# A change to a kernel

A Trainium2 kernel in raw Bass. Each change is traced through the code before it is run; then its result is given, and at the end why.

## The inputs

From the reference program:

~~~python
kernel_name = 'mk_perceiver_d2_seqx_r8_18cf1c'
~~~

The reference program's inputs, by name, type and shape:

~~~text
x: float32 [1, 64, 256]
ctx_512: float32 [1, 6272, 64]
L0_xattn_Wq: float32 [256, 256]
L0_xattn_Wkv_expand: float32 [512, 64]
L0_xattn_Wout: float32 [256, 256]
L0_attn_gamma: float32 [256]
L0_attn_beta: float32 [256]
L0_attn_W_in: float32 [1024, 256]
L0_attn_W_out: float32 [256, 512]
L0_attn_dt: float32 [512]
L0_ffn_Wg: float32 [8, 256, 256]
L0_ffn_Wu: float32 [8, 256, 256]
L0_ffn_Wd: float32 [8, 256, 256]
L0_ffn_Ga: float32 [2, 256, 64]
L0_ffn_Gb: float32 [2, 64, 256]
L0_ffn_Ua: float32 [2, 256, 64]
L0_ffn_Ub: float32 [2, 64, 256]
L0_ffn_Da: float32 [2, 256, 64]
L0_ffn_Db: float32 [2, 64, 256]
L0_ffn_Wr: float32 [256, 8]
L0_ffn_temperature: float32 [1]
L1_xattn_Wq: float32 [2048, 256]
L1_xattn_w_kc_q: float32 [16, 128, 192]
L1_xattn_w_kc_kv: float32 [16, 128, 64]
L1_xattn_W_qr: float32 [16, 192, 64]
L1_xattn_W_kr: float32 [16, 64, 64]
L1_xattn_Wo: float32 [256, 2048]
L1_attn_W_attn: float32 [256, 768]
L1_attn_b_attn: float32 [768]
L1_attn_W_proj: float32 [256, 256]
L1_attn_b_proj: float32 [256]
L1_ffn_router_w: float32 [32, 256]
L1_ffn_w_gate: float32 [32, 256, 96]
L1_ffn_w_up: float32 [32, 256, 96]
L1_ffn_w_down: float32 [32, 96, 256]
~~~

## The kernel

This version passes the check below. Parts that the changes do not touch are left out, as marked.

~~~python
from contextlib import ExitStack
import math
import numpy as np
import concourse.bass as bass
from concourse import mybir
F32 = mybir.dt.float32
F32R = mybir.dt.float32r
BF16 = mybir.dt.bfloat16
ALU = mybir.AluOpType
ACT = mybir.ActivationFunctionType
AX = mybir.AxisListType.X
P = 128
S = 64
D = 256
# ... lines 15 to 20 left out
C_E, C_F, C_R, C_LORA = 8, 256, 64, 2
# ... lines 22 to 24 left out
CTX, L = 6272, 64
NT = CTX // P
X_H, X_K, X_CQ, X_R = 16, 128, 192, 64
# ... lines 28 to 30 left out
GRP = 2
GH = X_H // GRP
GQ = GH * S
QT = GQ // P
KGROUPS = -(-NT // 4)
# ... lines 36 to 38 left out
BANK = 512
C_ID, C_ADDA, C_CAPA, C_ADDE, C_CAPE, C_PAR, C_BLKA, C_BLKE, C_ROPE, C_ONE, C_NH = (
    0, 128, 192, 256, 320, 384, 386, 394, 410, 666, 667)
C_N = 672
def constants():
# ... lines 44 to 47 left out
    seen = col[None, :] <= row[:, None]
# ... lines 49 to 59 left out
    for n, t in enumerate((cos[:, :X_HALF], cos[:, X_HALF:], sin[:, :X_HALF], sin[:, X_HALF:])):
# ... lines 61 to 74 left out
QHK_BANK = (6, 7, 4)
QBIG_BANK = (2, 3)
QWIDE_BANK = (3, 2)
Q_BANK = (2, 4)
FOLD_BANK = (4, 3, 6, 3)
FOLD_OPS = 2
ROPE_TILES = (slice(0, 25), slice(25, 49))
UNIT_GROUP = (0, 0, 1)
UNIT_FIRST = (0, 16, 0)
UNIT_TILES = (16, 33, 49)
UNIT_BASE = (0, 16, 49, 98)
UNITS = 3
SLICE = (512, 470, 484)
MAX_BASE = (0, 16, 52, 104)
ACC_BANK = (0, 4, 0)
SCORE_BANK = (1, 2, 3)
# ... lines 91 to 97 stand in the diff
MAX_ROW_BANK = (4, 7, 7)
MAX_EARLY = 2
MAX_STEPS = (7, 15)
OUT_BANK = (((7, 0), (7, 1), (4, 0), (4, 1)),) * 2 + (((6, 0), (7, 0), (2, 0), (3, 0)),)
SUM_BANK = 1
QUERIES_STEP = 2
JOIN_STEP, JOIN_TILE = 2, 44
ROW_STEP, DEN_STEP, OUT_STEP = 1, 7, 11
def key_slices(u):
    first, end = UNIT_FIRST[u] * P, (UNIT_FIRST[u] + UNIT_TILES[u]) * P
    return [(a, min(a + SLICE[u], end)) for a in range(first, end, SLICE[u])]
def maxes_at(u, k):
    if u + 1 >= UNITS:
        return range(0)
    early = 0 if u else MAX_EARLY
    steps, total = MAX_STEPS[u], MAX_BASE[u + 2] - MAX_BASE[u + 1] - early
# ... lines 114 to 135 left out
def build(nc, dram, out):
    with ExitStack() as ctx:
# ... lines 138 to 140 left out
        def at(name, col, shape, dtype=F32):
            assert col + math.prod(shape[1:]) <= width, name
            return nc.alloc_sbuf_tensor_at(name, shape, dtype, offset=base + 4 * col)
# ... lines 144 to 148 left out
        R6 = 32896
        R7 = 36200
        R8 = 42472
        R9 = 46056
        R10 = 49128
        VEC = R10 + C_N + 3 * D + 2 * P
        WORK = VEC + 512
# ... lines 156 to 162 left out
        q_wide = at("q_wide", R1 + 5120, [X_HALF, 2, GH, S])
# ... lines 164 to 166 left out
        x_kckv = at("x_kckv", R2 + 7168, [P, X_H, L])
        l1_down = at("l1_down", R2, [P, F_PAIRS * F_CH, 2, D])
        x_wo = at("x_wo", R3, [P, X_H, D])
        att_a = dict(kbd=at("kbd_a", R4, [P, DC, 8, S]), sc=at("sc_a", R4 + 1024, [P, 8, S]),
                     pt=at("pt_a", R4 + 1536, [P, 4, P]))
        x_qk = at("x_qk", R4, [X_HALF, 2, X_H, L])
        e_w = at("e_w", R4, [P, DC, 3 * D])
        e_wp = at("e_wp", R4 + 1536, [P, DC, D])
        turned = at("turned", R5, [P, NT, L])
        a_wq = at("a_wq", R5 + 3136, [P, DC, D])
        a_wkv = at("a_wkv", R5 + 3648, [L, 2 * D])
        a_wo = at("a_wo", R5 + 4160, [P, DC, D])
        a_ctx = at("a_ctx", R5 + 4672, [L, 2, S])
        dt_row = at("dt_row", R5 + 4800, [P, B_INNER])
        keys = at("keys", R5, [P, CTX], F32R)
        att_e = dict(kbd=at("kbd_e", R5, [P, DC, 16, S]), sc=at("sc_e", R5 + 2048, [P, 16, S]),
# ... lines 183 to 189 stand in the diff
        q_hh = at("q_hh", R8, [P, X_H * S], F32R)
        q_lm = at("q_lm", R8 + 1024, [P, X_H * S], F32R)
        q_lm0 = at("q_lm0", R8 + 2048, [P, GQ], F32R)
        probs = at("probs", R1 + 8192, [P, PROBS, GQ])
        x_wqr = at("x_wqr", R8, [P, X_H // 2, X_CQ])
        x_wkr = at("x_wkr", R8 + 1536, [P, X_H // 2, L])
        lora_in = at("lora_in", R8 + 2048, [P, DC, C_LORA, 2, C_R])
        lora_mid = at("lora_mid", R8 + 2560, [P, DC, C_LORA, C_R])
        lora_out = at("lora_out", R8 + 2816, [P, 3, D])
        c_mid = at("c_mid", R8, [P, 4, C_F])
        c_midT = at("c_midT", R8 + 1024, [P, 4, 2, P])
# ... lines 201 to 207 stand in the diff
        q_max_pad = at("q_max_pad", R9 + 2480, [P, L + 2 * QT], F32R)
        w_diff = at("w_diff", R9 + 2432, [P, QT])
        w_old = at("w_old", R9 + 2440, [P, QT])
        d_inv = at("d_inv", R9 + 2456, [P, UNITS, QT])
        f_wr = at("f_wr", R9 + 2640, [P, DC, F_E])
        e_bv = at("e_bv", R9 + 2704, [P, D])
        cst = at("cst", R10, [P, C_N])
        res = at("res", R10 + C_N, [S, D])
        nrm = at("nrm", R10 + C_N + D, [S, D])
        nrm2 = at("nrm2", R10 + C_N + 2 * D, [S, D])
        e_bp = at("e_bp", R10 + C_N + 2 * D, [S, D])
        xT = at("xT", R10 + C_N + 3 * D, [P, DC, 2, S])
        vec = at("vec", VEC, [P, 512])
        b_clip = at("b_clip", WORK, [P, 8, S])
        b_sig = at("b_sig", WORK + 512, [P, 8, S])
        b_z = at("b_z", WORK + 1024, [P, 4, S])
        den_dve = [at("den_dve0", WORK, [P, GQ]), at("den_dve1", R8 + 2560, [P, GQ]), at("den_dve2", R9 + 1896, [P, GQ])]
# ... lines 225 to 229 left out
        sel = at("sel", WORK, [P, 1 + QT, S])
        out_sb = at("out_sb", R8 + 2560, [P, QT, D])
        oT = at("oT", WORK + 1536, [P, P])
        ident_r = at("ident_r", WORK + 1664, [P, P], F32R)
        warm_data = at("warm_data", R6 + 3240, [P, P], BF16)
        ident = cst[:, C_ID:C_ID + P]
        q_max_split = q_max_pad[:, L:L + 2 * QT].rearrange("p (j n) -> p j n", n=2)
        rope_q = cst[0:X_HALF, C_ROPE:C_ROPE + 4 * S].rearrange("p (n s) -> p n s", n=4)
        used = [0]
        def cols(w, rows=P):
# ... lines 240 to 257 left out
        minus_half = cols(1, S)
        f_exp, f_left, w_f = cols(F_E), cols(F_E), cols(F_E // 2)
        f_shift = cols(1)
        ps = ctx.enter_context(nc.psum_tensor("ps", [P, 8 * BANK], F32))
        def bank(b, n=BANK, start=0, rows=slice(0, P)):
            return ps[rows, b * BANK + start:b * BANK + start + n]
# ... lines 264 to 266 left out
        def ev(name):
            if name not in sems:
                sems[name] = ctx.enter_context(nc.semaphore(name))
            return sems[name]
# ... lines 271 to 288 left out
        def _(sp):
            def load(name, dst, src):
                sp.dma_start(dst, src).then_inc(ev("ld_" + name), 16)
            load("x", res[:, :], dram["x"])
# ... lines 293 to 295 left out
            for part, at_t in enumerate(ROPE_TILES):
                load(f"ctx{part}", ctx_sb[:, at_t, :], dram["ctx"][:, at_t, :])
                load(f"rope{part}", rope_sb[:, :, at_t, :], dram["rope"][:, :, at_t, :])
# ... lines 299 to 314 left out
            load("wo", x_wo[:, 0:GH, :], dram["x_wo"][:, 0:GH, :])
            load("wq", x_wq[:, :, :], dram["x_wq"])
            load("kcq", x_kcq[:, :, :], dram["x_kcq"])
            load("wo_late", x_wo[:, GH:X_H, :], dram["x_wo"][:, GH:X_H, :])
# ... lines 319 to 347 left out
                sp.wait_ge(ev(name), n)
            load("fgu_late", l1_gu[:, 1, GU_EARLY:F_E // 2, :], dram["f_gu"][:, 1, GU_EARLY:F_E // 2, :])
            sp.wait_ge(ev("result"), 1)
            sp.dma_start(out, res[:, :]).then_inc(ev("stored"), 16)
            sp.wait_ge(ev("stored"), 16)
        @block.gpsimd
        def _(pool):
            def norm_scale(t):
                n = 2 if t == "b" else 1
                pool.wait_ge(ev("variance"), variances(t))
                pool.tensor_tensor(rstd[:, 0:n], var_eps[:, 0:n], minus_half.broadcast_to([S, n]),
                                   ALU.pow).then_inc(ev("rstd"), 1)
            def shift_first_half(t):
                sc, half = att[t]["sc"], att[t]["nh"] // 2
                pool.wait_ge(ev("att_max"), ATTENTIONS.index(t) + 1)
# ... lines 363 to 371 stand in the diff
            loaded(pool, "ctx0")
            loaded(pool, "rope0")
            pool.tensor_tensor(kv[:, at_t, 0:L].rearrange("p t (f e) -> p t f e", e=2),
                               ctx_sb[:, at_t, :].rearrange("p t (f e) -> p t f e", e=2),
                               rope_sb[:, 1, at_t, :].unsqueeze(3).broadcast_to([P, at_t.stop, L // 2, 2]),
                               ALU.mult).then_inc(ev("rope_cos"), 1)
# ... lines 378 to 384 stand in the diff
                pool.wait_ge(ev("probs"), UNIT_BASE[u] + t + 1)
                if not any(not summed_on_dve(u, w) for w in range(t)):
                    if u == 2:
                        pool.wait_ge(ev("den_joined"), 1)
                    pool.tensor_copy(acc, probs[:, (UNIT_BASE[u] + t) % PROBS, :]).then_inc(ev(done), 1)
                else:
                    pool.wait_ge(ev(done), n - 1)
                    pool.tensor_tensor(acc, acc, probs[:, (UNIT_BASE[u] + t) % PROBS, :],
# ... lines 393 to 405 stand in the diff
                pool.tensor_tensor(dst[:, hs, :], q_wide[:, half, :, :],
                                   rope_q[:, k, :].unsqueeze(1).broadcast_to([X_HALF, GH, S]),
                                   ALU.mult).then_inc(ev("q_rot_pool"), 1)
            pool.wait_ge(ev("q_rot_pool"), 4)
            pool.tensor_tensor(q_lo[:, hs, :], q_lo[:, hs, :], q_hi_sin[:, hs, :],
                               ALU.subtract).then_inc(ev("q_roped"), 1)
            pool.tensor_tensor(q_hi[:, hs, :], q_hi[:, hs, :], q_lo_sin[:, hs, :],
                               ALU.add).then_inc(ev("q_roped"), 1)
            for u in range(UNITS):
                for t in range(UNIT_TILES[u]):
                    if not summed_on_dve(u, t):
                        sum_probs(u, t)
            norm_scale("e")
            shift_first_half("e")
            norm_scale("f")
        @block.scalar
        def _(act):
# ... lines 423 to 428 left out
            def probs_turned(t):
                pairs = att[t]["nh"] // 2
                for u in range(2):
                    act.wait_ge(ev(t + "_probsT_psum"), u + 1)
                    act.activation(att[t]["pt"][:, u * pairs // 2:(u + 1) * pairs // 2, :],
                                   bank(6 + u, pairs // 2 * P).rearrange("p (j q) -> p j q", j=pairs // 2),
                                   ACT.Copy).then_inc(ev(t + "_probsT"), 1)
# ... lines 436 to 439 left out
            act.activation(ident_r[:, :], ident, ACT.Copy).then_inc(ev("ident_r"), 1)
            act.wait_ge(ev("a_q_psum"), 1)
            act.activation(qT, bank(3, DC * S).rearrange("p (c s) -> p c s", c=DC), ACT.Copy,
# ... lines 443 to 450 left out
            def keys_folded(n):
                act.wait_ge(ev("qk_fold_psum"), n + 1)
                act.activation(x_qk[:, n // 2, 8 * (n % 2):8 * (n % 2) + 8, :],
                               bank(QK_BANK[n], rows=slice(0, X_HALF)).rearrange("p (h d) -> p h d", h=8),
                               ACT.Copy).then_inc(ev("qk_fold"), 1)
# ... lines 456 to 465 left out
            act.preload_act_table(ACT.Exp)
            act.wait_ge(ev("c_dist"), 1)
            act.activation(w_zone, dist, ACT.Exp, scale=-1.0 / 0.1).then_inc(ev("c_exp"), 1)
            act.activation(fallback[:, 0:C_E], dist, ACT.Exp, scale=-1.0 / 0.3).then_inc(ev("c_exp"), 1)
            act.preload_act_table(ACT.Silu)
            act.wait_ge(ev("qk_fold_psum"), 4)
            for j in range(C_E // 2):
                if j == C_LORA_PAIR:
                    act.wait_ge(ev("lora_x_psum"), 1)
                    act.activation(lora_x[:, :, :], bank(6, 2 * S).rearrange("p (q s) -> p q s", q=2),
                                   ACT.Copy).then_inc(ev("lora_x"), 1)
                act.wait_ge(ev("c_gu"), j + 1)
                act.activation(c_mid[:, j, :], bank(2 + j, C_F), ACT.Silu).then_inc(ev("c_silu"), 1)
                if j == 2:
                    act.wait_ge(ev("c_midT_psum"), 1)
# ... lines 481 to 498 stand in the diff
                heads = x_wo[:, 4 * n:4 * n + 4, :].rearrange("p (c e) d -> p c e d", e=2)
                for e in range(2):
                    src = bank(FOLD_BANK[n], rows=slice(e * L, e * L + L)).rearrange("p (c d) -> p c d", c=2)
                    act.activation(heads[e * L:e * L + L, :, e, :], src, ACT.Copy).then_inc(ev("wo_fold"), 1)
            def queries_back(n):
                h, nh = ((0, 4), (4, 4), (8, 8))[n]
                act.wait_ge(ev("qhk_psum"), n + 1)
                act.activation(qhk[:, h:h + nh, :], bank(QHK_BANK[n], nh * S).rearrange("p (h s) -> p h s", h=nh),
                               ACT.Copy).then_inc(ev("qhk"), 1)
            def queries_high(g):
                q, at_q = bank(Q_BANK[g], GQ, rows=slice(0, L)), slice(g * GQ, (g + 1) * GQ)
                act.wait_ge(ev("q_psum"), g + 1)
                act.activation(q_hh[0:L, at_q], q, ACT.Copy).then_inc(ev("q_high"), 1)
                if g:
                    act.wait_ge(ev("q_high"), g + 1)
                    act.activation(q_hh[L:2 * L, at_q], q_hh[0:L, at_q].bitcast(F32),
                                   ACT.Copy).then_inc(ev("q_high_twice"), 1)
            act.wait_ge(ev("c_midT_psum"), 2)
            act.activation(c_midT[:, 2, :, :], bank(MID_BANK[2], 2 * P, MID_AT[2]).rearrange("p (f q) -> p f q", f=2),
                           ACT.Copy).then_inc(ev("c_midT"), 1)
# ... lines 519 to 528 stand in the diff
                    queries_back(0)
                if n == 3:
                    queries_back(1)
                if n == 5:
                    output_weights(2)
                if n == 6:
                    queries_high(0)
                if n == 9:
                    output_weights(3)
            act.wait_ge(ev("qwide_psum"), 1)
            for half in range(2):
                act.activation(q_wide[:, half, :, :],
                               bank(QWIDE_BANK[half], rows=slice(0, X_HALF)).rearrange("p (h s) -> p h s", h=GH),
                               ACT.Copy).then_inc(ev("q_wide"), 1)
            def exp_scores(u, t):
                n = UNIT_BASE[u] + t
# ... lines 545 to 550 left out
            for u in range(UNITS):
                for t in range(UNIT_TILES[u]):
# ... lines 553 to 555 left out
                    if u == 1 and t == 3:
                        act.wait_ge(ev("weighted"), UNIT_BASE[1])
                        act.activation(ctx_un[:, 0, :], bank(ACC_BANK[0], GQ), ACT.Copy).then_inc(ev("ctx_un"), 1)
# ... lines 559 to 562 left out
            for half in range(2):
                at_h = slice(half * GQ // 2, (half + 1) * GQ // 2)
                act.activation(ctx_un[:, 2, at_h], bank(ACC_BANK[2], GQ // 2, half * GQ // 2),
                               ACT.Copy).then_inc(ev("ctx_un"), 1)
            for j in (0, 2):
                act.wait_ge(ev("d_out"), QT + j + 1)
                b, at_b = OUT_BANK[UNITS - 1][j]
                act.activation(out_sb[:, j, :], bank(b, D, at_b * D), ACT.Copy).then_inc(ev("ctx_un"), 1)
# ... lines 571 to 587 left out
        def _(dve):
            def norm(t, src, dst, meanwhile=None):
                link(dve, dve.bn_stats(stats, src))
                link(dve, dve.bn_aggr(mean_var, stats))
                dve.tensor_scalar(var_eps[:, 0:1], mean_var[:, 1:2], EPS, None, ALU.add).then_inc(ev("variance"), 1)
                if meanwhile:
                    meanwhile()
                dve.wait_ge(ev("rstd"), 1 + NORMS.index(t))
                dve.tensor_scalar(dst, src, mean_var[:, 0:1], rstd[:, 0:1], ALU.subtract,
                                  ALU.mult).then_inc(ev("norm"), 1)
            def centre(src, dst):
                link(dve, dve.bn_stats(stats, src))
                link(dve, dve.bn_aggr(mean_var, stats))
                dve.tensor_scalar(dst, src, mean_var[:, 0:1], None, ALU.subtract).then_inc(ev("norm"), 1)
# ... lines 602 to 606 left out
            def norm_b():
                link(dve, dve.bn_stats(stats, res[:, :]))
# ... lines 609 to 613 left out
                dve.tensor_scalar(nrm2[:, :], res[:, :], mean_var[:, 0:1], rstd[:, 1:2], ALU.subtract,
                                  ALU.mult).then_inc(ev("norm_b2"), 1)
                dve.tensor_scalar(nrm[:, :], res[:, :], mean_var[:, 0:1], rstd[:, 0:1], ALU.subtract,
                                  ALU.mult).then_inc(ev("norm"), 1)
            lh = L // 2
            sin = rope_sb[:, 0, :, :]
            def rope_sin(part, hi):
                a, b = (lh, 0) if hi else (0, lh)
                at_t = ROPE_TILES[part]
                n = at_t.stop - at_t.start
                loaded(dve, f"ctx{part}")
                loaded(dve, f"rope{part}")
                dve.tensor_tensor(
                    turned[:, at_t, a:a + lh].rearrange("p t (f e) -> p t f e", e=2),
                    ctx_sb[:, at_t, b:b + lh].rearrange("p t (f e) -> p t f e", e=2),
                    sin[:, at_t, a // 2:a // 2 + lh // 2].unsqueeze(3).broadcast_to([P, n, lh // 2, 2]),
                    ALU.mult).then_inc(ev("rope_sin"), 1)
            cos_done = []
            def rope_cos(hi):
                at_t, at_f = ROPE_TILES[1], slice(lh, L) if hi else slice(0, lh)
                n = at_t.stop - at_t.start
                return mark(dve.tensor_tensor(kv[:, at_t, at_f].rearrange("p t (f e) -> p t f e", e=2),
                                  ctx_sb[:, at_t, at_f].rearrange("p t (f e) -> p t f e", e=2),
                                  rope_sb[:, 1, at_t, at_f.start // 2:at_f.stop // 2].unsqueeze(3).broadcast_to(
                                      [P, n, lh // 2, 2]), ALU.mult))
            def rope_sum(part, hi):
                at_t, at_f = ROPE_TILES[part], slice(lh, L) if hi else slice(0, lh)
# ... lines 641 to 645 left out
                dve.tensor_tensor(kv[:, at_t, at_f], kv[:, at_t, at_f], turned[:, at_t, at_f],
                                  ALU.add if hi else ALU.subtract).then_inc(ev("roped"), 1)
# ... lines 648 to 674 left out
            def softmax(t):
# ... lines 676 to 682 left out
                scores = ps[:, 4 * BANK:4 * BANK + nh * S].rearrange("p (h k) -> p h k", h=nh)
                for u, hs in enumerate(halves):
# ... lines 685 to 688 left out
                    else:
                        link(dve, dve.tensor_tensor(scores[:, hs, :], scores[:, hs, :], cap, ALU.min))
                        link(dve, dve.tensor_reduce(row_max[:, hs], scores[:, hs, :], AX, ALU.max))
                        dve.tensor_tensor(sc[:, hs, :], scores[:, hs, :], each(row_max, hs),
                                          ALU.subtract).then_inc(ev("att_shifted_dve"), 1)
                value_blocks(t)
                for u, hs in enumerate(halves):
# ... lines 696 to 705 left out
            def add_columns(b):
                for half in range(2):
                    at_h = slice(half * P, (half + 1) * P)
                    ins = dve.tensor_tensor(res[:, at_h], half_columns(b, half), res[:, at_h], ALU.add)
# ... lines 710 to 712 left out
            def add_halves(done, count, b, last):
                dve.wait_ge(ev(done), count)
                link(dve, dve.tensor_tensor(res[:, :], bank(b, D, rows=slice(0, S)), res[:, :], ALU.add))
                ins = dve.tensor_tensor(res[:, :], bank(b, D, rows=slice(S, 2 * S)), res[:, :], ALU.add)
# ... lines 717 to 722 left out
            norm("a", res[:, :], nrm[:, :])
# ... lines 724 to 740 left out
            dve.wait_ge(ev("norm"), 1 + NORMS.index("b"))
            link(dve, dve.tensor_tensor(res[:, :], res[:, :], nrm[:, :], ALU.add))
# ... lines 743 to 764 left out
            norm("c", res[:, :], nrm[:, :])
# ... lines 766 to 769 left out
            link(dve, dve.tensor_scalar(dist, inh, GOLDEN_CENTER, None, ALU.subtract))
# ... lines 771 to 789 left out
                                               accum_out=w_sum))
            link(dve, dve.tensor_scalar(w_sum, w_sum, 1e-8, None, ALU.max))
            link(dve, dve.reciprocal(w_sum, w_sum))
            for half in range(2):
                r = slice(half * S, half * S + S)
                link(dve, dve.tensor_scalar(w_c[r, :], w_zone.rearrange("p (j e) -> p e j", e=2)[r, half, :],
                                            w_sum[r, :], None, ALU.mult))
            for j in range(C_E // 2):
                dve.wait_ge(ev("c_silu"), j + 1)
                dve.scalar_tensor_tensor(c_mid[:, j, :], c_mid[:, j, :], w_c[:, C_PAIR[j]:C_PAIR[j] + 1],
                                         bank(2 + j, C_F, C_F),
                                         ALU.mult, ALU.mult).then_inc(ev("c_mid"), 1)
                if j in (1, 2):
                    cos_done.append(rope_cos(j - 1))
            dve.wait_ge(ev("c_midT_psum"), 2)
            dve.tensor_copy(c_midT[:, 3, :, :], bank(MID_BANK[3], 2 * P, MID_AT[3]).rearrange(
# ... lines 806 to 818 stand in the diff
                def tab(k):
                    return rope_q[:, k, :].unsqueeze(1).broadcast_to([X_HALF, nh, S])
                lo, hi = (bank(QBIG_BANK[part], nh * S, k * nh * S, rows=slice(0, X_HALF)).rearrange(
                    "p (h s) -> p h s", h=nh) for k in range(2))
                dve.wait_ge(ev("qbig_psum"), part + 1)
                dve.tensor_tensor(q_lo[:, hs, :], lo, tab(0), ALU.mult).then_inc(ev("q_rot"), 1)
                dve.tensor_tensor(q_hi[:, hs, :], hi, tab(1), ALU.mult).then_inc(ev("q_rot"), 1)
                dve.tensor_tensor(q_hi_sin[:, hs, :], hi, tab(2), ALU.mult).then_inc(ev("q_rot"), 1)
                dve.tensor_tensor(q_lo_sin[:, hs, :], lo, tab(3), ALU.mult).then_inc(ev("q_rot"), 1)
                dve.wait_ge(ev("q_rot"), 4 * part + 4)
                dve.tensor_tensor(q_lo[:, hs, :], q_lo[:, hs, :], q_hi_sin[:, hs, :],
                                  ALU.subtract).then_inc(ev("q_roped"), 1)
                dve.tensor_tensor(q_hi[:, hs, :], q_hi[:, hs, :], q_lo_sin[:, hs, :],
                                  ALU.add).then_inc(ev("q_roped"), 1)
            def queries_low(g, dst):
                at_q = slice(g * GQ, (g + 1) * GQ)
# ... lines 835 to 854 stand in the diff
                a, b = key_slices(u)[k]
                if u == 1:
                    k += len(key_slices(0))
                dve.wait_ge(ev("max_scores"), n + 1)
                dve.tensor_reduce(key_max[:, UNIT_GROUP[u], j, k:k + 1], bank(MAX_BANK[n % 3], b - a), AX,
                                  ALU.max).then_inc(ev("key_max"), 1)
            def sum_probs(u, t):
                done, n = sums_done(u, t)
                acc = bank(DEN_ACC_BANK[u], GQ) if u else den_dve[0][:, :]
                if u == 2 and t == JOIN_TILE:
                    name, m = sums_done(u, last_sum(u, False))
                    dve.wait_ge(ev(name), m)
                    dve.wait_ge(ev(done), n - 1)
                    link(dve, dve.tensor_tensor(acc, acc, den_pool[u][:, :], ALU.add))
                dve.wait_ge(ev("probs"), UNIT_BASE[u] + t + 1)
# ... lines 870 to 878 left out
            def largest(u):
                seen = (len(key_slices(0)), 13, 13)[u]
                top_q = bank(MAX_ROW_BANK[u], QT)
# ... lines 882 to 885 left out
                if u == 1:
                    dve.tensor_tensor(w_diff[:, :], q_max0[:, :], top_q, ALU.subtract).then_inc(ev("w_diff"), 1)
                link(dve, dve.tensor_scalar(q_max_split[:, :, 0], top_q, -1.0, None, ALU.mult))
                dve.scalar_tensor_tensor(q_max_split[:, :, 1], top_q, -1.0, q_max_split[:, :, 0].bitcast(F32),
                                         ALU.mult, ALU.subtract).then_inc(ev("q_max"), 1)
# ... lines 891 to 908 left out
                link(dve, dve.tensor_tensor(ctx_un[:, 0, :], row, ctx_un[:, 0, :], ALU.mult))
                dve.wait_ge(ev("weighted"), UNIT_BASE[2])
                dve.tensor_tensor(ctx_un[:, 1, :], bank(ACC_BANK[1], GQ), ctx_un[:, 0, :], ALU.add).then_inc(
                    ev("ctx_joined"), 1)
            def add_output(u):
                for j in range(QT):
                    dve.wait_ge(ev("d_out"), (j | 1) + 1)
                    b, at_b = OUT_BANK[u][j]
                    out_j = bank(b, D, at_b * D)
                    if j == 0:
                        ins = dve.tensor_scalar(d_acc[:, :], out_j, d_inv[:, u, j:j + 1], None, ALU.mult)
                    else:
                        ins = dve.scalar_tensor_tensor(d_acc[:, :], out_j, d_inv[:, u, j:j + 1], d_acc[:, :],
                                                       ALU.mult, ALU.add)
                    ins.then_inc(ev("d_added"), 1)
# ... lines 924 to 931 stand in the diff
            for m in range(1, MAX_EARLY):
                maximum(1, m)
            for u in range(UNITS):
                steps = (UNIT_TILES[u] + 1) // 2
                for k in range(steps):
                    for m in maxes_at(u, k):
                        maximum(u + 1, m)
                    if u + 1 < UNITS and k == MAX_STEPS[u] - 1:
                        largest(u + 1)
                    if u == 0 and k == steps - 1:
                        queries_low(1, q_lm[0:L, GQ:2 * GQ])
                    for t in range(max(2 * k - 2, 0), 2 * k):
                        if summed_on_dve(u, t):
                            sum_probs(u, t)
                    if u + 1 < UNITS and k == steps - 1:
# ... lines 947 to 952 left out
                    if u == 2 and k == DEN_STEP + 1:
                        dve.wait_ge(ev("den_cols"), 1)
                        link(dve, dve.reciprocal(d_inv[:, 1, :], bank(DEN_BANK[1], QT, QT)))
                    if u == 2 and k == OUT_STEP + 1:
                        add_output(1)
                        for half in range(2):
                            link(dve, dve.tensor_tensor(res[:, :], res[:, :], d_acc[half * S:half * S + S, :], ALU.add))
                        link(dve, dve.tensor_tensor(sel[:, 0, :], ident[:, 0:S], ident[:, S:2 * S], ALU.add))
# ... lines 961 to 964 left out
            link(dve, dve.reciprocal(d_inv[:, 2, :], bank(DEN_BANK[2], QT, 2 * QT)))
            dve.tensor_tensor(sel[:, 1:1 + QT, :], sel[:, 0, :].unsqueeze(1).broadcast_to([P, QT, S]),
                              d_inv[:, 2, :].unsqueeze(2).broadcast_to([P, QT, S]), ALU.mult).then_inc(ev("d_added"), 1)
            for j in (1, 3):
                dve.wait_ge(ev("d_out"), QT + j + 1)
                b, at_b = OUT_BANK[UNITS - 1][j]
                dve.tensor_copy(out_sb[:, j, :], bank(b, D, at_b * D)).then_inc(ev("d_added"), 1)
            dve.wait_ge(ev("d_out"), 2 * QT + 1)
            link(dve, add_columns(SUM_BANK))
            norm("e", res[:, :], nrm[:, :])
            loaded(dve, "small")
            link(dve, dve.tensor_tensor(res[:, :], res[:, :], e_bp[:, :], ALU.add))
# ... lines 977 to 984 left out
            centre(res[:, :], nrm[:, :])
# ... lines 986 to 1017 left out
        def _(pe):
            def keep_warm(n, b):
                for _ in range(n):
                    pe.matmul(bank(b), warm_data[:, :], warm_data[:, :].unsqueeze(1).broadcast_to([P, BANK // P, P]),
                              start=True, stop=True)
            def turn_x(t, src, norm, b=0, warm=(0, 7)):
                if norm == "b":
                    pe.wait_ge(ev("norm_b2"), 1)
                else:
                    pe.wait_ge(ev("norm"), 1 + NORMS.index(norm))
                for c in range(DC):
                    ins = pe.transpose(bank(b, S, c * S), src[:, c * P:(c + 1) * P], ident[0:S, 0:S])
                ins.then_inc(ev("xT_psum"), 1)
                keep_warm(*warm)
            def mask_scores(t):
                add = cst[:, att[t]["add"]:att[t]["add"] + S].unsqueeze(1).broadcast_to([P, BANK // S, S])
                for k in range(att[t]["nh"] * S // BANK):
                    pe.matmul(bank(4 + k), ident, add, start=True, stop=False)
            def small_attention(t):
# ... lines 1037 to 1040 left out
                for k in range(nh * S // BANK):
                    pe.wait_ge(ev(t + "_kbd"), DC * (k + 1))
                    hs = slice(k * BANK // S, (k + 1) * BANK // S)
# ... lines 1044 to 1057 left out
                for u in range(2):
                    pe.wait_ge(ev(t + "_exp"), u + 1)
                    for j in range(u * pairs // 2, (u + 1) * pairs // 2):
                        ins = pe.transpose(bank(6 + u, P, (j % (pairs // 2)) * P), sc[:, j * P:(j + 1) * P], ident)
# ... lines 1062 to 1073 left out
                pe.transpose(bank(1, P), oT[:, :], ident).then_inc(ev("att_oT_psum"), 1)
# ... lines 1075 to 1096 left out
            turn_x("a", nrm, "a")
# ... lines 1098 to 1136 left out
            turn_x("c", nrm, "c", warm=(W["c_xT"], 1))
# ... lines 1138 to 1142 left out
            def turn_c(n):
                for j in range(2 * n, 2 * n + 2):
                    pe.wait_ge(ev("c_mid"), j + 1)
                    for f in range(2):
                        ins = pe.transpose(bank(MID_BANK[j], P, MID_AT[j] + f * P), c_mid[:, j, f * P:(f + 1) * P], ident)
# ... lines 1148 to 1150 left out
            for j in range(C_E // 2):
# ... lines 1152 to 1159 left out
                    ins.then_inc(ev("lora_x_psum"), 1)
                if j == C_E // 4:
                    loaded(pe, "cgu")
                for d in range(DC):
                    for e in range(2):
                        ins = pe.matmul(bank(2 + j, rows=slice(e * S, e * S + S)), xT[:, d, 0, :],
                                        l0_gu[:, d, 2 * j + e, :], start=(d == 0),
                                        stop=(d == DC - 1 and j != C_LORA_PAIR))
                if j == C_LORA_PAIR:
                    pe.wait_ge(ev("lora_x"), 1)
                    for q in range(2):
                        for e in range(C_LORA):
                            r = slice(e * C_R, (e + 1) * C_R)
                            ins = pe.matmul(bank(2 + j, C_F, q * C_F, rows=slice(e * S, e * S + S)), lora_x[r, q, :],
                                            lora_out[r, q, :], start=False, stop=(q == 1))
                ins.then_inc(ev("c_gu"), 1)
# ... lines 1176 to 1191 stand in the diff
                        pe.matmul(bank(C_SUM_BANK, D, rows=slice(e * S, e * S + S)), c_midT[:, j, f, e * S:e * S + S],
                                  l0_down[:, f, 2 * j + e, :], start=(j + f == 0), stop=False)
            loaded(pe, "cdown")
            pe.wait_ge(ev("c_midT"), 1)
            down_c(0)
            down_c(1)
            turn_c(1)
            turn_keys(0)
            pe.wait_ge(ev("c_midT"), 2)
            for f in range(2):
                for e in range(C_LORA):
                    ins = pe.matmul(bank(7, S, rows=slice(e * C_R, (e + 1) * C_R)), lora_mid[:, f, e, :],
                                    c_midT[:, C_LORA_PAIR, f, e * S:e * S + S], start=(f == 0), stop=(f == 1))
            ins.then_inc(ev("lora_m_psum"), 1)
            down_c(2)
            pe.wait_ge(ev("c_midT_dve"), 1)
# ... lines 1208 to 1227 left out
            turn_x("d", nrm, "d", 5, warm=(2, 7))
# ... lines 1229 to 1236 left out
            def wide_part(part):
                pe.wait_ge(ev("qhk"), part + 1)
                for h in range(GH // 2):
                    for half in range(2):
                        ins = pe.matmul(bank(QBIG_BANK[part], S, (half * GH // 2 + h) * S, rows=slice(0, X_HALF)),
                                        x_kcq[:, part * GH // 2 + h, half * X_HALF:(half + 1) * X_HALF],
                                        qhk[:, part * GH // 2 + h, :], start=True, stop=True)
                ins.then_inc(ev("qbig_psum"), 1)
            def first_query(h):
                for d in range(DC):
                    ins = pe.matmul(bank(QHK_BANK[2], S, h % GH * S), x_wq[:, d, h * X_K:(h + 1) * X_K],
# ... lines 1248 to 1250 left out
            def wide_query(h):
                pe.wait_ge(ev("qhk"), 3)
                for half in range(2):
                    ins = pe.matmul(bank(QWIDE_BANK[half], S, h % GH * S, rows=slice(0, X_HALF)),
# ... lines 1255 to 1258 left out
            def last_queries(g, heads):
                for h in heads:
                    for half, q in ((0, q_lo), (1, q_hi)):
                        ins = pe.matmul(bank(Q_BANK[g], S, (h % GH) * S, rows=slice(0, L)), x_qk[:, half, h, :],
                                        q[:, h, :], start=(half == 0), stop=(half == 1))
                return ins
            first_queries(QHK_BANK[0], range(0, GH // 2)).then_inc(ev("qhk_psum"), 1)
# ... lines 1266 to 1268 left out
            first_queries(QHK_BANK[1], range(GH // 2, GH)).then_inc(ev("qhk_psum"), 1)
# ... lines 1270 to 1276 left out
            last_queries(0, range(0, GH // 2))
            turn_keys(6)
            pe.wait_ge(ev("q_roped"), 4)
            last_queries(0, range(GH // 2, GH)).then_inc(ev("q_psum"), 1)
# ... lines 1281 to 1284 left out
            def max_scores(u, m):
                n = MAX_BASE[u] + m
                g, j = UNIT_GROUP[u], m % QT
                a, b = key_slices(u)[m // QT]
                if n >= 3:
                    pe.wait_ge(ev("key_max"), n - 2)
                pe.matmul(bank(MAX_BANK[n % 3], b - a), q_hh[:, g * GQ + j * P:g * GQ + (j + 1) * P], keys[:, a:b],
                          start=True, stop=True).then_inc(ev("max_scores"), 1)
            def max_row(u):
                pe.wait_ge(ev("ident_r"), 1)
                pe.wait_ge(ev("max_pad"), 1)
                pe.wait_ge(ev("q_max"), u + 1)
                for j in range(QT):
                    ins = pe.matmul(bank(SHIFT_BANK, P, j * P, rows=slice(0, L + 2)), q_max_pad[:, 2 * j:2 * j + L + 2],
                                    ident_r[:, :], start=True, stop=True)
                ins.then_inc(ev("q_max_row"), 1)
            def scores_begin(u, t):
                n, at_k, g = UNIT_BASE[u] + t, (UNIT_FIRST[u] + t) * P, UNIT_GROUP[u]
                if n >= 3:
                    pe.wait_ge(ev("probs"), n - 2)
                pe.matmul(bank(SCORE_BANK[n % 3], GQ), keys[:, at_k:at_k + P], q_hh[:, g * GQ:(g + 1) * GQ],
                          start=True, stop=False)
            def scores_end(u, t):
                n, at_k = UNIT_BASE[u] + t, (UNIT_FIRST[u] + t) * P
                pe.matmul(bank(SCORE_BANK[n % 3], GQ), keys1[0:L + 2, at_k:at_k + P], low_queries(u)[0:L + 2, :],
                          start=False, stop=True).then_inc(ev("scores"), 1)
            def weigh(u, k):
# ... lines 1312 to 1315 left out
                for t in pair:
                    pe.matmul(bank(ACC_BANK[u], GQ, rows=slice((t % 2) * L, (t % 2) * L + L)),
                              kv[:, UNIT_FIRST[u] + t, 0:L], probs[:, (UNIT_BASE[u] + t) % PROBS, :], start=(k == 0),
                              stop=(t >= UNIT_TILES[u] - 2)).then_inc(ev("weighted"), 1)
            def sum_columns(u):
                for j in range(QT):
                    ins = pe.matmul(bank(DEN_BANK[u], 1, u * QT + j), den_dve[u][:, j * P:(j + 1) * P],
                                    cst[:, C_ONE:C_ONE + 1], start=True, stop=True)
                return ins
            def output(u):
                g = UNIT_GROUP[u]
                loaded(pe, "wo_twice")
                if u == 2:
                    pe.wait_ge(ev("d_added"), QT)
                else:
                    pe.wait_ge(ev("ctx_joined"), 1)
                for j in range(QT):
                    if u == 2 and j % 2 == 0:
                        pe.wait_ge(ev("ctx_un"), 2 + j // 2)
                    b, at_b = OUT_BANK[u][j]
                    for h in (2 * j, 2 * j + 1):
                        ins = pe.matmul(bank(b, D, at_b * D, rows=slice((h % 2) * S, (h % 2) * S + S)),
                                        ctx_un[:, u, h * S:(h + 1) * S], x_wo[:, g * GH + h, :], start=True, stop=True)
                    ins.then_inc(ev("d_out"), 1)
# ... lines 1340 to 1346 stand in the diff
                    first_query(GH + m)
                    if m % 2:
                        turn_keys(9 + m // 2)
                elif m > GH:
                    if m == GH + 1:
                        pe.wait_ge(ev("wo_fold"), 4 * FOLD_OPS)
# ... lines 1353 to 1359 stand in the diff
            scores_begin(0, 0)
            pe.wait_ge(ev("q_wide"), 2)
# ... lines 1362 to 1367 stand in the diff
                    ahead = list(maxes_at(u, k))
                    if k and k % 2 == 0 and k < steps - 1:
                        weigh(u, k - 2)
                        weigh(u, k - 1)
                        for _ in range(min(2, len(ahead))):
                            max_scores(u + 1, ahead.pop(0))
                    for t in range(2 * k, min(2 * k + 2, UNIT_TILES[u])):
                        if t >= 3:
                            scores_begin(u, t)
                        scores_end(u, t)
                        if ahead:
                            max_scores(u + 1, ahead.pop(0))
                    for m in ahead:
                        max_scores(u + 1, m)
                    if u == 0 and k == QUERIES_STEP:
                        pe.wait_ge(ev("q_roped"), 6)
                        last_queries(1, range(GH, 2 * GH)).then_inc(ev("q_psum"), 1)
# ... lines 1385 to 1389 left out
                    if u == 2 and k == ROW_STEP:
                        pe.wait_ge(ev("w_old"), 1)
                        for j in range(QT):
                            ins = pe.matmul(bank(ROW_BANK, P, j * P), w_old[:, j:j + 1].broadcast_to([P, P]), ident,
# ... lines 1394 to 1413 left out
            pe.wait_ge(ev("d_added"), QT + 1)
            for j in range(QT):
                if j % 2:
                    pe.wait_ge(ev("d_added"), QT + 2 + j // 2)
                else:
                    pe.wait_ge(ev("ctx_un"), 4 + j // 2)
                for half in range(2):
                    ins = pe.matmul(half_columns(SUM_BANK, half), sel[:, 1 + j, :],
                                    out_sb[:, j, half * P:(half + 1) * P], start=(j == 0), stop=(j == QT - 1))
# ... lines 1423 to 1425 left out
            turn_x("e", nrm, "e", warm=(W["e_xT"], 6))
# ... lines 1427 to 1436 left out
            turn_x("f", nrm, "f", warm=(W["xT"], 5))
# ... lines 1438 to 1455 left out
            def turn_mid(n):
# ... lines 1457 to 1459 left out
                for c in range(F_CH):
                    ins = pe.transpose(bank(6 + n % 2, P, c * P), f_mid[:, n % 2, c * P:(c + 1) * P], ident)
# ... lines 1462 to 1480 left out
def kernel(**inputs):
# ... lines 1482 to 1495 left out
    data = {
# ... lines 1497 to 1513 left out
        "ctx": a["ctx_512"][0].reshape(P, NT, L),
        "rope": table.reshape(2, P, NT, L // 2).swapaxes(0, 1),
# ... lines 1516 to 1529 left out
    data = {k: np.ascontiguousarray(v) for k, v in data.items()}
# ... lines 1531 to 1536 left out
~~~

## The check

Each version is built for the chip and then run in the instruction-level simulator with its race detector on. The run must end, and the outputs must be finite and agree with the reference within bounds. A version can fail by a data race, a semaphore race, a deadlock, NaN or inf, wrong values, a read of memory that it has not written, or a refusal by the build. The simulator fills memory that was never written with NaN and refuses most reads of bytes that still belong to an earlier tile.

## Change 1, to the kernel above

~~~diff
--- before.py
+++ after.py
@@ -91,7 +91,7 @@
 MAX_BANK = (5, 6, 7)
 PROBS = 8
 SHIFT_BANK = 5
-POOL_KEYS = (9, 10, 11)
+KEY_RING, KEYS_BEFORE_D = 3, 6
 ROW_BANK = 7
 DEN_BANK = (6, 6, 1)
 DEN_ACC_BANK = (None, 0, 5)
@@ -183,7 +183,7 @@
                      pt=at("pt_e", R5 + 3072, [P, 8, P]))
         f_mid = at("f_mid", R5 + 4096, [P, 2, 4 * F_I])
         f_midT = at("f_midT", R5 + 4864, [P, 2, F_CH, P])
-        kv = at("kv", R6, [P, NT, L + 2])
+        kv = at("kv", R6, [P, NT, L])
         ctx_sb = at("ctx_sb", R7, [P, NT, L])
         rope_sb = at("rope_sb", R7 + 3136, [P, 2, NT, L // 2])
         keys1 = at("keys1", R7, [P, CTX], F32R)
@@ -201,7 +201,7 @@
         b_win = at("b_win", R9, [P, DC, 2 * B_INNER])
         b_wout = at("b_wout", R9 + 2048, [P, B_INNER // P, D])
         ctx_un = at("ctx_un", R9, [P, UNITS, GQ])
-        key_f32 = at("key_f32", R9, [L, len(POOL_KEYS), BANK])
+        key_parts = at("key_parts", R9, [P, KEY_RING, 4, P], F32R)
         d_acc = at("d_acc", R9 + 1536, [P, D])
         key_max = at("key_max", R9 + 1792, [P, 2, QT, 13])
         q_max0 = at("q_max0", R9 + 2408, [P, QT])
@@ -363,9 +363,8 @@
                 pool.tensor_tensor(sc[:, 0:half, :], sc[:, 0:half, :],
                                    row_max[:, 0:half].unsqueeze(2).broadcast_to([P, half, S]),
                                    ALU.subtract).then_inc(ev("att_shifted"), 1)
-            pool.memset(minus_half, -0.5)
-            pool.memset(kv[:, :, L:L + 2], 1.0).then_inc(ev("kv_ones"), 1)
-            pool.wait_ge(ev("kv_ones"), 1)
+            pool.memset(minus_half, -0.5).then_inc(ev("minus_half"), 1)
+            pool.wait_ge(ev("minus_half"), 1)
             norm_scale("a")
             shift_first_half("a")
             at_t = ROPE_TILES[0]
@@ -378,7 +377,25 @@
             norm_scale("b")
             norm_scale("c")
             pool.memset(q_max_pad[:, 0:L].bitcast(F32), 0.0).then_inc(ev("max_pad"), 1)
+            def split_keys(n):
+                at_t = slice(4 * n, min(4 * n + 4, NT))
+                nt = at_t.stop - at_t.start
+                high, low = key_parts[:, n % KEY_RING, 0:nt, 0:L], key_parts[:, n % KEY_RING, 0:nt, L:2 * L]
+                pool.wait_ge(ev("roped"), 2 if at_t.stop <= ROPE_TILES[0].stop else 4)
+                if n >= KEY_RING:
+                    pool.wait_ge(ev("keysT"), n - KEY_RING + 1)
+                pool.tensor_copy(high, kv[:, at_t, :]).then_inc(ev("key_parts"), 1)
+                pool.wait_ge(ev("key_parts"), 2 * n + 1)
+                pool.tensor_tensor(low, kv[:, at_t, :], high.bitcast(F32), ALU.subtract).then_inc(ev("key_parts"), 1)
+            pool.wait_ge(ev("c_mid"), 1)
+            for n in range(KEYS_BEFORE_D):
+                split_keys(n)
             norm_scale("d")
+            for n in range(KEYS_BEFORE_D, KGROUPS):
+                split_keys(n)
+            pool.wait_ge(ev("key_parts"), 2 * KGROUPS)
+            pool.memset(keys1[L:L + 2, :].bitcast(F32), 1.0).then_inc(ev("keys_ones"), 1)
+            pool.wait_ge(ev("keys_ones"), 1)
             def sum_probs(u, t):
                 done, n = sums_done(u, t)
                 acc = den_pool[u][:, :]
@@ -393,13 +410,6 @@
                                        ALU.add).then_inc(ev(done), 1)
             pool.wait_ge(ev("q_low"), 1)
             pool.tensor_copy(q_lm[0:L, 0:GQ], q_lm0[0:L, :].bitcast(F32)).then_inc(ev("q_low_twice"), 1)
-            for i, n in enumerate(POOL_KEYS):
-                at_k = slice(n * BANK, (n + 1) * BANK)
-                pool.wait_ge(ev("keys_f32"), i + 1)
-                pool.wait_ge(ev("keys_high"), n + 1)
-                pool.tensor_tensor(keys[L:2 * L, at_k], key_f32[:, i, :], keys1[0:L, at_k].bitcast(F32),
-                                   ALU.subtract).then_inc(ev("keys_low_pool"), 1)
-            pool.wait_ge(ev("keys_low_pool"), len(POOL_KEYS))
             hs = slice(GH, 2 * GH)
             pool.wait_ge(ev("q_wide"), 2)
             for dst, half, k in ((q_lo, 0, 0), (q_hi_sin, 1, 2), (q_hi, 1, 1), (q_lo_sin, 0, 3)):
@@ -481,18 +491,11 @@
                     act.activation(c_midT[:, 0:2, :, :], bank(MID_BANK[0]).rearrange("p (j f q) -> p j f q", j=2, f=2),
                                    ACT.Copy).then_inc(ev("c_midT"), 1)
             act.preload_act_table(ACT.Exp)
-            def keys_high(n):
+            def keys_back(n):
                 w, at_k = min(4, NT - 4 * n) * P, n * BANK
                 act.wait_ge(ev("keysT"), n + 1)
-                act.activation(keys1[0:L + 2, at_k:at_k + w], bank(n % 2, w, rows=slice(0, L + 2)),
-                               ACT.Copy).then_inc(ev("keys_high"), 1)
-                if n in POOL_KEYS:
-                    act.activation(key_f32[:, n - POOL_KEYS[0], :], bank(n % 2, rows=slice(0, L)),
-                                   ACT.Copy).then_inc(ev("keys_f32"), 1)
-            def keys_twice(n):
-                w, at_k = min(4, NT - 4 * n) * P, n * BANK
-                act.wait_ge(ev("keys_high"), n + 1)
-                act.activation(keys[0:L, at_k:at_k + w], keys1[0:L, at_k:at_k + w].bitcast(F32),
+                act.activation(keys[:, at_k:at_k + w], bank(n % 2, w), ACT.Copy).then_inc(ev("keys"), 1)
+                act.activation(keys1[0:L, at_k:at_k + w], bank(n % 2, w, rows=slice(0, L)),
                                ACT.Copy).then_inc(ev("keys_twice"), 1)
             def output_weights(n):
                 act.wait_ge(ev("wo_fold_psum"), n + 1)
@@ -519,10 +522,9 @@
             act.wait_ge(ev("lora_m_psum"), 1)
             act.activation(lora_m[:, :], bank(7, S), ACT.Copy).then_inc(ev("lora_m"), 1)
             for n in range(KGROUPS):
-                keys_high(n)
-                if n == POOL_KEYS[-1]:
+                keys_back(n)
+                if n == KGROUPS - 2:
                     queries_back(2)
-                keys_twice(n)
                 if n in (1, 2):
                     output_weights(n - 1)
                 if n == 2:
@@ -806,13 +808,6 @@
                 "p (f q) -> p f q", f=2)).then_inc(ev("c_midT_dve"), 1)
             rope_sum(1, 0)
             rope_sum(1, 1)
-            def keys_low(n):
-                w = min(4, NT - 4 * n) * P
-                dve.wait_ge(ev("keys_high"), n + 1)
-                dve.tensor_tensor(keys[L:2 * L, n * BANK:n * BANK + w], bank(n % 2, w, rows=slice(0, L)),
-                                  keys1[0:L, n * BANK:n * BANK + w].bitcast(F32),
-                                  ALU.subtract).then_inc(ev("keys_low"), 1)
-            keys_low(0)
             add_halves("c_sum", 1, C_SUM_BANK, False)
             def rotate(part):
                 hs, nh = slice(part * GH // 2, (part + 1) * GH // 2), GH // 2
@@ -835,20 +830,13 @@
                 dve.wait_ge(ev("q_high"), g + 1)
                 dve.tensor_tensor(dst, bank(Q_BANK[g], GQ, rows=slice(0, L)), q_hh[0:L, at_q].bitcast(F32),
                                   ALU.subtract).then_inc(ev("q_low"), 1)
-            norm("d", res[:, :], nrm[:, :], lambda: keys_low(1))
+            norm("d", res[:, :], nrm[:, :])
             turned_twice("d", 5)
-            keys_low(2)
-            keys_low(3)
             rotate(0)
-            keys_low(4)
             rotate(1)
-            keys_low(5)
-            keys_low(6)
             dve.wait_ge(ev("q_high"), 1)
             dve.tensor_copy(q_hh[L:2 * L, 0:GQ], q_hh[0:L, 0:GQ].bitcast(F32)).then_inc(ev("q_high_twice"), 1)
             queries_low(0, q_lm0[0:L, :])
-            keys_low(7)
-            keys_low(8)
             def maximum(u, m):
                 n = MAX_BASE[u] + m
                 k, j = m // QT, m % QT
@@ -924,8 +912,6 @@
                     dve.wait_ge(ev("d_added"), j + 1)
             for m in range(MAX_BASE[1]):
                 maximum(0, m)
-                if m == GH + 2:
-                    keys_low(KGROUPS - 1)
             largest(0)
             maximum(1, 0)
             shift(0)
@@ -1176,16 +1162,15 @@
                 if j == 2:
                     turn_c(0)
             def turn_keys(n):
-                pe.wait_ge(ev("roped"), 2 if 4 * n + 4 <= ROPE_TILES[0].stop else 4)
-                if n - 2 in POOL_KEYS:
-                    pe.wait_ge(ev("keys_f32"), n - 1 - POOL_KEYS[0])
-                elif n >= 2:
-                    pe.wait_ge(ev("keys_low"), n - 1)
-                for t in range(4 * n, min(4 * n + 4, NT)):
-                    ins = pe.transpose(bank(n % 2, P, (t % 4) * P, rows=slice(0, L + 2)), kv[:, t, :], ident)
+                pe.wait_ge(ev("key_parts"), 2 * n + 2)
+                if n >= 2:
+                    pe.wait_ge(ev("keys_twice"), n - 1)
+                for t in range(min(4, NT - 4 * n)):
+                    ins = pe.matmul(bank(n % 2, P, t * P), key_parts[:, n % KEY_RING, t, :], ident_r[:, :],
+                                    start=True, stop=True)
                 ins.then_inc(ev("keysT"), 1)
             pe.wait_ge(ev("c_inh"), 1)
-            pe.wait_ge(ev("kv_ones"), 1)
+            pe.wait_ge(ev("ident_r"), 1)
             def down_c(j):
                 for f in range(2):
                     for e in range(2):
@@ -1340,7 +1325,6 @@
             pe.wait_ge(ev("q_high_twice"), 1)
             for m in range(MAX_BASE[1]):
                 if m % QT == 0:
-                    pe.wait_ge(ev("keys_low"), m // QT + 1)
                     pe.wait_ge(ev("keys_twice"), m // QT + 1)
                 max_scores(0, m)
                 if m < GH:
@@ -1353,7 +1337,7 @@
                         pe.wait_ge(ev("q_low"), 1)
                     wide_query(m - 1)
             wide_query(X_H - 1)
-            pe.wait_ge(ev("keys_low_pool"), len(POOL_KEYS))
+            pe.wait_ge(ev("keys_twice"), KGROUPS)
             for m in range(MAX_EARLY):
                 max_scores(1, m)
             max_row(0)
@@ -1362,6 +1346,7 @@
             scores_begin(0, 1)
             scores_begin(0, 2)
             pe.wait_ge(ev("q_shift"), 1)
+            pe.wait_ge(ev("keys_ones"), 1)
             for u in range(UNITS):
                 steps = (UNIT_TILES[u] + 1) // 2
                 for k in range(steps):
~~~

### Trace

1. The hunks in order.
   - Constants: `POOL_KEYS` goes; `KEY_RING, KEYS_BEFORE_D = 3, 6` arrive.
   - `kv` shrinks from 49*66 = 3234 to 49*64 = 3136 columns.
   - `key_f32` at R9 becomes `key_parts`, 128 partitions, 3*4*128 = 1536 columns, F32R.
   - Pool: `kv_ones` becomes `minus_half`; `split_keys` is added around `norm_scale("d")`, then a memset of `keys1` rows 64:66 with `keys_ones`; the pool low-key loop goes.
   - ACT: `keys_back` replaces `keys_high` and `keys_twice`; semaphores `keys` and `keys_twice`; `queries_back(2)` stays at n = 11.
   - DVE: every `keys_low` goes.
   - PE: `turn_keys` becomes an F32R matmul with `ident_r` into banks 0 and 1, all 128 rows. Its waits and those before `max_scores` change, and a `keys_ones` wait is added.

2. Space. `key_parts` covers R9 to R9+1536, exactly up to `d_acc` at R9+1536, as `key_f32` did (3*512). `kv` ends at R6+3136, below `warm_data` at R6+3240. Its printed readers use `0:L`, `:` (now the same width) or, in `rope_sum`, `at_f`, a half of `0:L`. Closed.

3. Does the first write of `key_parts` hit live data? It aliases `b_win`. The pool runs `pool.wait_ge(ev("c_mid"), 1)` first. `c_mid` follows norm "c" on DVE, which follows the addition of the result of block b, so the reads of `b_win` are over. The later tenant `ctx_un[:, 0, :]` is written after `weighted` reaches 16, and the PE issues those matmuls after all `turn_keys`; the Trainium skill (TensorE page) says matmuls complete in program order. Closed.

4. The ring. For n = 0 the copy takes `key_parts` to 1, the pool waits for 1, and the subtraction takes it to 2. PE waits for `2 * n + 2` = 2. For n = 3, slot 0 is reused after `keysT >= 1`, the last matmul of `turn_keys(0)`. For n = 12, slot 0 again, it waits for `keysT >= 10`, which is `turn_keys(9)`. The final wait is for 26. All correct. The subtraction reads `high` on its own partitions after a wait for 2n+1, so both its data and the previous increments are in.

5. Source of `split_keys`: n = 5 stops at tile 24 <= 25, so `roped >= 2` is enough. n = 6 stops at 28 and waits for 4. n = 12 covers tile 48 alone, and PE runs `range(min(4, NT - 4 * n))` = one trip. No unwritten tile is read.

6. The matmul. `key_parts[:, slot, t, :]` is [128 positions, 128], `ident_r` is [128, 128], both F32R, and the output is 128 fp32 columns in one bank. It gives keys in columns with high in rows 0:64 and low in rows 64:128. The old layout of `keys` was the same: high in `0:L`, low in `L:2 * L`; `keys1[0:L]` holds high. Each matmul starts and stops alone, so clearing the bank's bits harms no open sum. Both parts are rounded by their F32R writes on the pool, which already wrote F32R low keys in the passing kernel. Values are unchanged apart from rounding of the small low part.

7. PSUM reuse. `turn_keys(n)` for n >= 2 waits for `keys_twice >= n - 1`, the second ACT read of group n-2. The first read carries only `keys`, on which nothing waits. ACT is strict FIFO by the TensorE page, and the second read is behind the first. The same increment also covers the `keys` write for `max_scores`. Closed. `scores_begin(0, 0)` writes bank 1 after `pe.wait_ge(ev("keys_twice"), KGROUPS)`, so both banks have been read out.

8. Does ACT overwrite `turned`, `ctx_sb` or `rope_sb` too early, now that no DVE `keys_low` stands between? Groups 0 to 2 write columns up to 1536, which is tiles 0 to 23, part 0, finished at `roped >= 2`. Group 3 writes columns 1536 to 2048, tiles 24 to 31, part 1, while its own chain asks only for `roped >= 2`. That is a real suspicion. ACT, however, runs `queries_back(0)` after n = 2, waiting for `qhk_psum >= 1`. PE raises that after `turn_x("d", ...)`, which waits for norm "d", and DVE issues that norm after `rope_sum(1, 1)` and `add_halves`. So part 1 is read before `keys_back(3)`. Closed by `queries_back(0)`.

9. The ones rows. `keys1[L:L + 2, :]` overlaps `ctx_sb` and `rope_sb`. The memset comes after `key_parts` 26, which includes `roped >= 4`, so both parts are finished. ACT writes only rows 0:64, so nothing overwrites the ones. The reader `scores_end` uses `keys1[0:L + 2]`, and the PE waits for `keys_ones` before the loop; `scores_begin` reads only `keys`. Closed.

10. Deadlock around "d". The pool must finish `split_keys(5)` before `norm_scale("d")`, which needs `keysT >= 3`, that is `turn_keys(0)` to `turn_keys(2)` ahead of `turn_x("d")` on the PE. `turn_keys(0)` is printed ahead of it. The places of groups 1 and 2 are in left-out lines. Group 1 had to be ahead before as well, since norm "d" ran `keys_low(1)` as its `meanwhile`. For group 2 ACT's order (`keys_back(2)`, then `queries_back(0)`) fits a place ahead of "d" but does not prove it. `turn_keys(2)` itself needs `keys_twice >= 1`, and ACT reaches `keys_back(0)` after `lora_m_psum`, which PE has raised. No printed line forms a cycle.

11. Deadlock later. At m = 1, 3, 5, 7 PE runs `turn_keys(9)` to `turn_keys(12)`. `turn_keys(12)` needs `keys_twice >= 11`, group 10, which ACT does before `queries_back(2)`. That one follows group 11, turned at m = 5, and its queries end with `first_query(15)` at m = 7, before `turn_keys(12)`. The pool's `split_keys(12)` needs `turn_keys(9)`, reached at m = 1. `queries_high(0)` sits after `keys_back(6)`; PE turns group 6 before the last queries of group 0. DVE's `maximum` calls no longer have a `keys_low` among them; they depend on the keys only through `max_scores`. The later `q_low_twice` needs nothing that waits on it in the printed lines. No cycle.

12. Removed waits. `kv_ones` is replaced on PE by `ident_r`, raised early by ACT. `ident_r` at WORK+1664 lies above `oT`, which ends at WORK+1664, and above `b_z`, which ends at WORK+1280. The `minus_half` memset still has a wait before its first `pow`. The `keys_low` and `keys_low_pool` waits on PE have printed replacements in `keys_twice`; Pool's own `keys_low_pool` wait goes with its loop.

13. Weighing. Every printed access closes. The riskiest new access is the ACT write of group 3 over part 1 of `turned` and `ctx_sb`, closed by `queries_back(0)` waiting for `qhk_psum`. The remaining risk is a deadlock should `turn_keys(2)` stand after `turn_x("d")` in unseen lines. The value 6 equals the three early groups plus the ring of three, which fits the placement. The forecast is a pass.

Verdict before the run: it passes the check (chance of passing: 78 in 100).

### Result

The version passed the check. It also gave the right result on a Trainium2 chip.

## Why change 1 passed

A near version failed with a data race:

~~~text
RaceCondition: Serialization hazard (Pool instruction with Q7 core 4 writing SBUF partitions 64-79 then Pool instruction with Q7 core 0 writing SBUF partitions 64-79): the earlier instruction is Pool instruction #39 and engine Pool is only synchronized with Pool instructions through #38 when the current instruction issues; two Q7 cores both reading, or both writing, the same 16 SBUF partitions at the same time can corrupt data and hang the Pool engine (seen on trn2 hardware). Make the Pool engine wait for the earlier instruction's completion before it issues the current one.
Earlier instruction:
[cut]
~~~

From that version to this one:

~~~diff
--- before.py
+++ after.py
@@ -394,5 +394,7 @@
             for n in range(KEYS_BEFORE_D, KGROUPS):
                 split_keys(n)
+            pool.wait_ge(ev("key_parts"), 2 * KGROUPS)
             pool.memset(keys1[L:L + 2, :].bitcast(F32), 1.0).then_inc(ev("keys_ones"), 1)
+            pool.wait_ge(ev("keys_ones"), 1)
             def sum_probs(u, t):
                 done, n = sums_done(u, t)
~~~

The fragile place is on Pool, where `split_keys(12)` is followed by the memset of `keys1[L:L + 2, :]`. The last subtraction writes `low`, all 128 partitions from start 0, so core 4 writes partitions 64-79. The memset starts at partition 64, so by the message's counting core 0 writes 64-79. The bytes differ (`key_parts` against `keys1`), yet two cores use the same 16 partitions.

The rule comes from the message: Pool must wait for the earlier instruction's completion. The GPSIMD page agrees that consecutive Pool instructions are no barrier between cores. `pool.wait_ge(ev("key_parts"), 2 * KGROUPS)` waits for 26, the subtraction of n = 12. Without it, the last own wait is 2*12+1 = 25, the copy. That matches "synchronized with Pool instructions through #38", with #39 likely the subtraction.

The second added wait, on `keys_ones`, keeps the memset's core 0 apart from later Pool work in which core 4 serves partitions 64-79, such as the 96-row query products. Removing only that wait is not run. The near run stopped at the first hazard, and this version passed the simulator and gave the right result on the chip.

The trace in hindsight. The forecast was right, but its reasons miss the deciding hazard. Step 4 noted "The final wait is for 26", and step 9 used that wait only to order the ones rows against `roped`; neither compared the Q7 cores of a start-0 write and a start-64 memset. Step 8 is false in "tiles 24 to 31, part 1": `ROPE_TILES` puts tile 24 in part 0, so only tiles 25 to 31 are part 1. Its closing by `queries_back(0)` still stands. Step 10 rested on left-out lines for `turn_keys(1)` and `turn_keys(2)`, and step 13 on a guess from 6 = 3 + 3. The pass settles that deadlock doubt: the simulated run ended.

To carry over. When a Pool instruction with a different start partition is put next to another Pool instruction, list which Q7 core serves each 16 partitions in both, and require a completion wait wherever different cores meet, even if the tensors are different.
